# A change to a kernel

A Trainium2 kernel in raw Bass. Each change is traced through the code before it is run; then its result is given, and at the end why.

## The inputs

From the reference program:

~~~python
kernel_name = 'mk_adj_resnorm_d2_adj_r2_0b7c56'
~~~

The reference program's inputs, by name, type and shape:

~~~text
x: float32 [64, 128, 128]
adj: int32 [64, 128, 128]
nodemask: float32 [64, 128]
L0_gnn_W_fwd: float32 [128, 128]
L0_gnn_W_bwd: float32 [128, 128]
L0_gnn_W_loop: float32 [128, 128]
L0_gnn_Wg_fwd: float32 [128, 128]
L0_gnn_Wg_bwd: float32 [128, 128]
L0_gnn_Wg_loop: float32 [128, 128]
L0_gnn_b_fwd: float32 [39, 128]
L0_gnn_b_bwd: float32 [39, 128]
L0_gnn_b_loop: float32 [1, 128]
L0_gnn_bg_fwd: float32 [39, 128]
L0_gnn_bg_bwd: float32 [39, 128]
L0_gnn_bg_loop: float32 [1, 128]
L1_gnn_W: float32 [128, 128]
L1_gnn_a: float32 [256]
~~~

## The kernel

This version passes the check below.

~~~python
import concourse.bass as bass
from concourse import mybir
from contextlib import ExitStack
F32 = mybir.dt.float32
BF16 = mybir.dt.bfloat16
I32 = mybir.dt.int32
ALU = mybir.AluOpType
ACT = mybir.ActivationFunctionType
X_AXIS = mybir.AxisListType.X
B, N, D = 64, 128, 128
G = 4
GROUPS = B // G
RING = 4
AGES = 5
RELATIONS = 39
EPS = 1e-5
SLOPE = 0.2
MASKED = -2.0 ** 126
FLOOR = -1e30
WARM_PRODUCTS = (7, 3)
PARTS = 3
TERMS = PARTS * G * 2
class Group:
    def __init__(self, quad, offset, live=True):
        self.quad, self.offset, self.live = quad, offset, live
        self.slot = offset % RING
        self.half = offset % 2
        self.done = RING * quad + offset + 1
        self.loads = 16 * (quad + offset // RING + 1)
        self.stores = 16 * (2 * quad + offset // 2 + 2)
    def back(self, n):
        return Group(self.quad, self.offset - n)
def steps(engine, quad0, body, after_first=None):
    def step(quad, j, k):
        groups = []
        for age in range(AGES):
            live = k is None or 0 <= k - age < GROUPS
            groups.append(Group(quad, j - age, live))
        body(*groups)
    for k in range(RING):
        step(quad0, k, k)
        if k == 0 and after_first:
            after_first()
    with engine.Fori(quad0 + 1, quad0 + GROUPS // RING) as quad:
        for j in range(RING):
            step(quad, j, None)
    for j in range(AGES - 1):
        step(quad0 + GROUPS // RING, j, GROUPS + j)
def wait_reuse(engine, semaphore, count):
    if not isinstance(count, int) or count > 0:
        engine.wait_ge(semaphore, count)
def gnn_kernel(nc, x_both, adj, loop_weights, loop_biases, w_dir, wT_dir, wgT_dir, rel_bias, att_weights,
               selectors, out):
    extra_dram = nc.dram_tensor("relation_messages", [N, B, D], F32, kind="Internal").ap()
    ctx = ExitStack()
    with ctx:
        def sb(name, shape, dt=F32):
            return ctx.enter_context(nc.sbuf_tensor(name, shape, dt))
        def sem(name):
            return ctx.enter_context(nc.semaphore(name))
        x_sb = sb("x_sb", [128, RING, 2, G, 128])
        adj_sb = sb("adj_sb", [N, RING, G, N], I32)
        extra_sb = sb("extra_sb", [N, RING, G, D])
        gate_sb = sb("gate_sb", [N, 2, G, D])
        vals_sb = sb("vals_sb", [N, 2, G, D])
        one_sb = sb("one_sb", [N, 2, G, N])
        zero_sb = sb("zero_sb", [N, RING, G, N], BF16)
        sum_sb = sb("sum_sb", [N, 2, G, D])
        y_sb = sb("y_sb", [N, RING, G, D])
        stats1 = sb("stats1", [N, 2, G, 6])
        mv1 = sb("mv1", [N, 2, G, 2])
        norm1 = sb("norm1", [N, RING, 2, G])
        yT_sb = sb("yT_sb", [D, 2, G, N])
        wh_sb = sb("wh_sb", [N, RING, G, D + 2])
        parts_sb = sb("parts_sb", [N, 2, PARTS, G, 2], BF16)
        rest_sb = sb("rest_sb", [N, 2, G, 2])
        rows_sb = sb("rows_sb", [TERMS, 2, N], BF16)
        slope_sb = sb("slope_sb", [N, 2, G, N])
        logit_sb = sb("logit_sb", [N, 2, G, N])
        rowmax = sb("rowmax", [N, 2, G])
        negmax = sb("negmax", [N, 2, G])
        e_sb = sb("e_sb", [N, 2, G, N])
        rowsum = sb("rowsum", [N, 2, G])
        safesum = sb("safesum", [N, 2, G])
        y_scale = sb("y_scale", [N, 2, G])
        eT_sb = sb("eT_sb", [N, 2, G, N])
        z_sb = sb("z_sb", [N, 2, G, D])
        stats2 = sb("stats2", [N, 2, G, 6])
        mv2 = sb("mv2", [N, 2, G, 2])
        norm2 = sb("norm2", [N, 2, 5, G])
        out_sb = sb("out_sb", [N, 2, G, D])
        adj_over = sb("adj_over", [N, 2, G, N])
        adj_sum = sb("adj_sum", [N, 2])
        adj_total = sb("adj_total", [N, 1])
        adj_high = sb("adj_high", [N, 1])
        flag_sb = sb("flag_sb", [1, 1], I32)
        ident_bf = sb("ident_bf", [128, 128], BF16)
        masked_ident = sb("masked_ident", [128, 128], BF16)
        sel_f = sb("sel_f", [TERMS, 2, G, N])
        sel = sb("sel", [TERMS, 2, G, N], BF16)
        ones_f = sb("ones_f", [128, 1])
        ones_bf = sb("ones_bf", [128, 128], BF16)
        zeros_f = sb("zeros_f", [128, 128])
        zero_cols = sb("zero_cols", [N, G, 2])
        neg_one = sb("neg_one", [N, 1])
        act_warm = sb("act_warm", [N, 1])
        neg_half = sb("neg_half", [N, G])
        eps_sb = sb("eps_sb", [N, G])
        loop_in = sb("loop_in", [D, 3 * D])
        whg = sb("whg", [D, 2 * D])
        att_in = sb("att_in", [D, 4 * D + 4])
        w1u = sb("w1u", [D, D + 2])
        wdir_sb = sb("wdir_sb", [D, 2, D])
        wgTdir_sb = sb("wgTdir_sb", [D, 2, D])
        whg_dir = sb("whg_dir", [D, 2, 2 * D])
        bias_in = sb("bias_in", [128, 2 * D])
        bias_rest = sb("bias_rest", [128, 2 * D])
        bias_part = sb("bias_part", [128, PARTS, 2 * D], BF16)
        bias_bf = sb("bias_bf", [128, 2 * D], BF16)
        rel_adj = sb("rel_adj", [N, N], I32)
        rel_xT = sb("rel_xT", [D, N])
        rel_adjf = sb("rel_adjf", [N, N])
        rel_adjT = sb("rel_adjT", [N, N])
        rel_hg = sb("rel_hg", [N, 2, 2 * D])
        rel_rows = sb("rel_rows", [N, 2, 2 * D])
        rel_pre = sb("rel_pre", [N, 2, 2 * D])
        rel_gate = sb("rel_gate", [N, 2, D])
        rel_mask = sb("rel_mask", [N, 2, N])
        rel_vals = sb("rel_vals", [N, 2, D])
        rel_id = sb("rel_id", [N, 1])
        rel_out = sb("rel_out", [N, D])
        w_sb, wgT_sb, wT_sb = (loop_in[:, i * D:(i + 1) * D] for i in range(3))
        ident, centre_sb, watt_sb = (att_in[:, i * D:(i + 1) * D] for i in range(3))
        a_sb = att_in[:, 3 * D:3 * D + 2]
        w1u_raw = att_in[:, 3 * D + 2:4 * D + 4]
        def bank(name, free=(512,), dt=F32):
            return ctx.enter_context(nc.psum_tensor(name, [128, *free], dt))
        ps_t0 = bank("ps_t0", (G, 128))
        ps_t1 = bank("ps_t1", (G, 128))
        ps_hg = [bank(f"ps_hg{i}", (2, 256)) for i in range(2)]
        ps_o = bank("ps_o", (G, 128))
        ps_w0 = bank("ps_w0")
        ps_w1 = bank("ps_w1")
        ps_m = bank("ps_m", (G, 128))
        wh_ps = [t[:, 0:2 * (D + 2)].rearrange("p (b d) -> p b d", b=2) for t in (ps_w0, ps_w1)]
        rows_ps = ps_w0[0:TERMS, 384:448].bitcast(BF16)
        logit_ps = ps_w1[:, :].rearrange("p (b d) -> p b d", b=G)
        s_x = [sem(f"x_in{i}") for i in range(RING)]
        s_adj = [sem(f"adj_in{i}") for i in range(RING)]
        s_extra = [sem(f"extra_in{i}") for i in range(RING)]
        s_stored = [sem(f"stored{i}") for i in range(2)]
        s_w0, s_w1 = sem("loop_weights_in"), sem("loop_biases_in")
        s_w2, s_w3 = sem("attention_weights_in"), sem("selectors_in")
        names = ("hg_ready0 hg_ready1 gate_ready0 gate_ready1 vals0_ready vals_ready one_ready zero_ready over_ready total_ready "
                 "o_ready sum_ready y_ready stats1_ready mv1_ready var1_ready rstd1_ready "
                 "yT_ready yT_copied wh_ready0 wh_ready1 wh_copied hi_ready rest_ready mid_ready parts_ready "
                 "rows_ready rows_copied logit_ready slope_ready lrelu_ready rowmax_ready negmax_ready e_ready eT_ready "
                 "eT_copied m_ready safesum_ready y_scale_ready square_ready eps_ready z_ready stats2_ready mv2_ready negmean2_ready var2_ready "
                 "rstd2_ready out_ready")
        s = {name: sem(name) for name in names.split()}
        s_const = sem("constants_ready")
        s_setup_pe = sem("setup_products")
        s_setup_dve = sem("setup_copies")
        s_flag = sem("flag_steps")
        s_dir_in, s_dir_pe, s_dir_dve = sem("dir_weights_in"), sem("dir_products"), sem("dir_copies")
        s_rel_in, s_rel_rows, s_rel_store = sem("rel_in"), sem("rel_rows_in"), sem("rel_stored")
        s_rel_pe, s_rel_dve, s_rel_act = sem("rel_products"), sem("rel_vector"), sem("rel_gates")
        REL_PE = RELATIONS + 5
        REL_DVE = 4 * RELATIONS + 4
        LOOP_COPIES = 8
        block = ctx.enter_context(nc.Block())
        @block.sync
        def _(sp):
            QUADS = GROUPS // RING
            def load(g, first):
                wait_reuse(sp, s["vals_ready"], g.back(RING).done)
                wait_reuse(sp, s["y_ready"], g.back(RING).done)
                wait_reuse(sp, s["zero_ready"], g.back(RING).done)
                wait_reuse(sp, s["one_ready"], g.back(RING).done)
                wait_reuse(sp, s["over_ready"], g.back(RING).done)
                at = RING * (g.quad - first) + g.offset
                sp.dma_start(x_sb[:, g.slot].rearrange("p t b n -> p (t b n)"), x_both[:, bass.ds(at, 1), :])\
                    .then_inc(s_x[g.slot], 16)
                sp.dma_start(adj_sb[:, g.slot], adj[:, bass.ds(at * G, G), :]).then_inc(s_adj[g.slot], 16)
                if first:
                    sp.dma_start(extra_sb[:, g.slot], extra_dram[:, bass.ds(at * G, G), :])\
                        .then_inc(s_extra[g.slot], 16)
            def store(g, first):
                at = RING * (g.quad - first) + g.offset
                sp.wait_ge(s["out_ready"], g.done)
                sp.dma_start(out[:, bass.ds(at * G, G), :], out_sb[:, g.half]).then_inc(s_stored[g.half], 16)
            def run(first):
                load(Group(first, 0), first)
                load(Group(first, 1), first)
                for j in range(RING):
                    load(Group(first, j + 2), first)
                with sp.Fori(first + 1, first + QUADS - 1) as quad:
                    for j in range(RING):
                        load(Group(quad, j + 2), first)
                        store(Group(quad, j - RING), first)
                last = first + QUADS - 1
                for j in range(RING):
                    if j < 2:
                        load(Group(last, j + 2), first)
                    store(Group(last, j - RING), first)
                for j in range(RING):
                    store(Group(last, j), first)
                end = Group(last, RING - 1)
                for g in (end.back(1), end):
                    sp.wait_ge(s_stored[g.half], g.stores)
            for half in s_stored:
                sp.sem_inc(half, 16)
            sp.dma_start(loop_in[:, :], loop_weights).then_inc(s_w0, 16)
            run(0)
            sp.wait_ge(s_flag, 4)
            some = sp.value_load(flag_sb[0:1, 0:1], min_val=0, max_val=N)
            with sp.If(some > 0):
                sp.dma_start(wdir_sb[:, :, :], w_dir).then_inc(s_dir_in, 16)
                sp.dma_start(wgTdir_sb[:, :, :], wgT_dir).then_inc(s_dir_in, 16)
                sp.dma_start(whg_dir[:, :, 0:D], wT_dir).then_inc(s_dir_in, 16)
                with sp.Fori(0, B) as b:
                    group, graph = b // G, b % G
                    wait_reuse(sp, s_rel_store, 16 * b)
                    sp.dma_start(rel_xT[:, :], x_both[:, bass.ds(group, 1), bass.ds(graph * N + G * D, N)])\
                        .then_inc(s_rel_in, 16)
                    sp.dma_start(rel_adj[:, :], adj[:, bass.ds(b, 1), :]).then_inc(s_rel_in, 16)
                    with sp.Fori(0, RELATIONS) as r:
                        sp.wait_ge(s_rel_act, RELATIONS * b + r)
                        sp.wait_ge(s_rel_pe, REL_PE * b + r + 4)
                        sp.dma_start(rel_rows[:, :, :].rearrange("p a d -> p (a d)"),
                                     rel_bias[bass.ds(r, 1), :].broadcast_to([128, 4 * D]))\
                            .then_inc(s_rel_rows, 16)
                    sp.wait_ge(s_rel_dve, REL_DVE * (b + 1))
                    sp.dma_start(extra_dram[:, bass.ds(b, 1), :], rel_out[:, :]).then_inc(s_rel_store, 16)
                sp.wait_ge(s_rel_store, 16 * B)
                run(QUADS)
        @block.tensor
        def _(pe):
            def warm(products):
                for _ in range(products):
                    nc.tensor.matmul(ps_m[:, :, :], ones_bf[:, :], ones_bf[:, :].unsqueeze(1).broadcast_to([128, G, 128]),
                                     start=True, stop=True)
            pe.wait_ge(s_const, 4)
            warm(WARM_PRODUCTS[0])
            pe.wait_ge(s_w0, 16)
            nc.tensor.matmul(ps_o[:, 0, :], w_sb, wgT_sb, start=True, stop=True).then_inc(s_setup_pe, 1)
            warm(WARM_PRODUCTS[1])
            pe.wait_ge(s_w2, 16)
            nc.tensor.matmul(ps_m[:, 0, 0:2], watt_sb, a_sb, start=True, stop=True).then_inc(s_setup_pe, 1)
            pe.wait_ge(s_setup_dve, LOOP_COPIES)
            def attention_weights():
                pe.wait_ge(s_setup_dve, LOOP_COPIES + 2)
                nc.tensor.matmul(ps_m[:, 1:3, :].rearrange("p a b -> p (a b)")[:, 0:D + 2], centre_sb, w1u_raw,
                                 start=True, stop=True).then_inc(s_setup_pe, 1)
            both_biases = bias_bf[0:96, :].unsqueeze(1).broadcast_to([96, 2, 2 * D])
            def h_g(a, p):
                nc.tensor.matmul(ps_hg[p][:, :, :], ones_bf[0:96, :], both_biases, start=True, stop=False)
                for i in range(2):
                    last = nc.tensor.matmul(ps_hg[p][:, i, :], x_sb[:, a.slot, 1, 2 * p + i, :], whg[:, :],
                                            start=False, stop=(i == 1))
                last.then_inc(s[f"hg_ready{p}"], 1)
            def body(a, b, c, d, e):
                if a.live:
                    pe.wait_ge(s_x[a.slot], a.loads)
                    wait_reuse(pe, s["vals0_ready"], b.done)
                    h_g(a, 0)
                if b.live:
                    pe.wait_ge(s["one_ready"], b.done)
                    pe.wait_ge(s["vals_ready"], b.done)
                    wait_reuse(pe, s["y_ready"], c.done)
                    for i in range(G):
                        last = nc.tensor.matmul(ps_o[:, i, :], one_sb[:, b.half, i, :], vals_sb[:, b.half, i, :],
                                                start=True, stop=True)
                    last.then_inc(s["o_ready"], 1)
                if a.live and not d.live:
                    h_g(a, 1)
                if c.live:
                    pe.wait_ge(s["parts_ready"], c.done)
                    pe.wait_ge(s["wh_copied"], c.done)
                    nc.tensor.transpose(rows_ps, parts_sb[:, c.half].rearrange("n p b t -> n (p b t)"),
                                        ident_bf[:, :]).then_inc(s["rows_ready"], 1)
                if d.live:
                    pe.wait_ge(s["e_ready"], d.done)
                    wait_reuse(pe, s["eT_copied"], e.done)
                    for i in range(G):
                        last = nc.tensor.transpose(ps_t1[:, i, :], e_sb[:, d.half, i, :], ident)
                    last.then_inc(s["eT_ready"], 1)
                if c.live:
                    pe.wait_ge(s["zero_ready"], c.done)
                    pe.wait_ge(s["rows_copied"], c.done)
                    nc.tensor.matmul(logit_ps, masked_ident[:, :], zero_sb[:, c.slot], start=True, stop=False)
                    nc.tensor.matmul(logit_ps, rows_sb[:, c.half, :], sel[:, 0], start=False, stop=False)
                    for i in range(G):
                        last = nc.tensor.matmul(logit_ps[:, i, :], sel[:, 1, i, :], rows_sb[:, c.half, :],
                                                start=False, stop=(i == G - 1))
                    last.then_inc(s["logit_ready"], 1)
                if b.live:
                    pe.wait_ge(s["y_ready"], b.done)
                    wait_reuse(pe, s["yT_copied"], c.done)
                    for i in range(G):
                        last = nc.tensor.transpose(ps_t0[:, i, :], y_sb[:, b.slot, i, :], ident)
                    last.then_inc(s["yT_ready"], 1)
                if d.live:
                    pe.wait_ge(s["eT_copied"], d.done)
                    wait_reuse(pe, s["z_ready"], e.done)
                    for i in range(G):
                        last = nc.tensor.matmul(ps_m[:, i, :], eT_sb[:, d.half, i, :], wh_sb[:, d.slot, i, 0:D],
                                                start=True, stop=True)
                    last.then_inc(s["m_ready"], 1)
                if a.live and d.live:
                    h_g(a, 1)
                if b.live:
                    pe.wait_ge(s["yT_copied"], b.done)
                    wait_reuse(pe, s["rows_copied"], c.done)
                    for p in range(2):
                        if p == 1:
                            wait_reuse(pe, s["lrelu_ready"], c.done)
                        for i in range(2):
                            last = nc.tensor.matmul(wh_ps[p][:, i, :], yT_sb[:, b.half, 2 * p + i, :], w1u[:, :],
                                                    start=True, stop=True)
                        last.then_inc(s[f"wh_ready{p}"], 1)
            steps(pe, 0, body, attention_weights)
            pe.wait_ge(s_flag, 2)
            pe.wait_ge(s["yT_copied"], GROUPS)
            nc.tensor.matmul(ps_t0[0:1, 0, 0:1], adj_high[:, :], ones_f[:, :], start=True, stop=True)\
                .then_inc(s_flag, 1)
            pe.wait_ge(s_flag, 4)
            some = pe.value_load(flag_sb[0:1, 0:1], min_val=0, max_val=N)
            with pe.If(some > 0):
                pe.wait_ge(s_dir_in, 48)
                for i in range(2):
                    last = nc.tensor.matmul(ps_o[:, i, :], wdir_sb[:, i, :], wgTdir_sb[:, i, :], start=True, stop=True)
                last.then_inc(s_dir_pe, 1)
                pe.wait_ge(s_dir_dve, 1)
                with pe.Fori(0, B) as b:
                    pe.wait_ge(s_rel_in, 32 * b + 32)
                    pe.wait_ge(s_rel_dve, REL_DVE * b + 1)
                    nc.tensor.transpose(ps_t1[:, 0, :], rel_adjf[:, :], ident).then_inc(s_rel_pe, 1)
                    for i in range(2):
                        nc.tensor.matmul(ps_hg[i][:, 0, :], rel_xT[:, :], whg_dir[:, i, :], start=True, stop=True)\
                            .then_inc(s_rel_pe, 1)
                    nc.tensor.matmul(ps_o[:, 0, :], zeros_f[:, :], zeros_f[:, :], start=True, stop=False)\
                        .then_inc(s_rel_pe, 1)
                    with pe.Fori(0, RELATIONS) as r:
                        pe.wait_ge(s_rel_dve, REL_DVE * b + 4 * r + 7)
                        nc.tensor.matmul(ps_o[:, 0, :], rel_mask[:, 0, :], rel_vals[:, 0, :], start=False, stop=False)
                        nc.tensor.matmul(ps_o[:, 0, :], rel_mask[:, 1, :], rel_vals[:, 1, :], start=False, stop=False)\
                            .then_inc(s_rel_pe, 1)
                    nc.tensor.matmul(ps_o[:, 0, :], zeros_f[:, :], zeros_f[:, :], start=False, stop=True)\
                        .then_inc(s_rel_pe, 1)
                    pe.wait_ge(s_rel_dve, REL_DVE * (b + 1))
                steps(pe, GROUPS // RING, body)
        @block.scalar
        def _(act):
            act.dma_start(bias_in[:, :], loop_biases.broadcast_to([128, 2 * D])).then_inc(s_w1, 16)
            act.dma_start(att_in[:, 0:4 * D + 2], att_weights).then_inc(s_w2, 16)
            act.dma_start(sel_f[:, :, :, :], selectors.rearrange("r (c b n) -> r c b n", c=2, b=G)).then_inc(s_w3, 16)
            act.wait_ge(s_const, 4)
            nc.scalar.activation(act_warm[:, :], neg_one[:, :], ACT.Tanh, scale=0.5)
            def gates(a, p):
                act.wait_ge(s[f"hg_ready{p}"], a.done)
                nc.scalar.activation(gate_sb[:, a.half, 2 * p:2 * p + 2, :], ps_hg[p][:, :, D:2 * D],
                                     ACT.Tanh, scale=0.5).then_inc(s[f"gate_ready{p}"], 1)
            def body(a, b, c, d, e):
                if d.live:
                    act.wait_ge(s["negmax_ready"], d.done)
                    for i in range(G):
                        last = nc.scalar.activation(e_sb[:, d.half, i, :], logit_sb[:, d.half, i, :], ACT.Exp,
                                                    bias=negmax[:, d.half, i:i + 1],
                                                    accum_out=rowsum[:, d.half, i:i + 1])
                    last.then_inc(s["e_ready"], 1)
                if c.live:
                    act.wait_ge(s["rows_ready"], c.done)
                    wait_reuse(act, s["logit_ready"], e.done)
                    nc.scalar.copy(rows_sb[:, c.half, :], rows_ps).then_inc(s["rows_copied"], 1)
                if a.live:
                    wait_reuse(act, s["vals_ready"], c.done)
                    gates(a, 0)
                if d.live:
                    act.wait_ge(s["eT_ready"], d.done)
                    nc.scalar.copy(eT_sb[:, d.half], ps_t1[:, :, :]).then_inc(s["eT_copied"], 1)
                if c.live:
                    act.wait_ge(s["logit_ready"], c.done)
                    wait_reuse(act, s["lrelu_ready"], e.done)
                    nc.scalar.mul(slope_sb[:, c.half], logit_ps, SLOPE).then_inc(s["slope_ready"], 1)
                if b.live:
                    act.wait_ge(s["yT_ready"], b.done)
                    wait_reuse(act, s["wh_ready1"], b.back(2).done)
                    nc.scalar.copy(yT_sb[:, b.half], ps_t0[:, :, :]).then_inc(s["yT_copied"], 1)
                if a.live:
                    if not d.live:
                        gates(a, 1)
                    act.wait_ge(s_adj[a.slot], a.loads)
                    wait_reuse(act, s["total_ready"], c.done)
                    nc.scalar.activation(adj_over[:, a.half], adj_sb[:, a.slot], ACT.Relu, bias=neg_one[:, :],
                                         accum_out=adj_sum[:, a.half:a.half + 1]).then_inc(s["over_ready"], 1)
                if a.live and d.live:
                    gates(a, 1)
                if b.live:
                    act.wait_ge(s["rstd1_ready"], b.done)
                    for i in range(G):
                        if i % 2 == 0:
                            act.wait_ge(s[f"wh_ready{i // 2}"], b.done)
                        last = nc.scalar.mul(wh_sb[:, b.slot, i, :], wh_ps[i // 2][:, i % 2, :],
                                             norm1[:, b.slot, 1, i:i + 1])
                    last.then_inc(s["wh_copied"], 1)
            steps(act, 0, body)
            act.wait_ge(s_flag, 4)
            some = act.value_load(flag_sb[0:1, 0:1], min_val=0, max_val=N)
            with act.If(some > 0):
                with act.Fori(0, B) as b:
                    with act.Fori(0, RELATIONS) as r:
                        act.wait_ge(s_rel_dve, REL_DVE * b + 4 * r + 5)
                        nc.scalar.activation(rel_gate[:, :, :], rel_pre[:, :, D:2 * D], ACT.Tanh, scale=0.5)\
                            .then_inc(s_rel_act, 1)
                steps(act, GROUPS // RING, body)
        @block.vector
        def _(dve):
            nc.vector.memset(bias_bf[:, :], 0.0).then_inc(s_const, 1)
            nc.vector.memset(ones_bf[:, :], 1.0).then_inc(s_const, 1)
            nc.vector.memset(neg_one[:, :], -1.0).then_inc(s_const, 1)
            dve.wait_ge(s_w1, 16)
            nc.vector.tensor_scalar(bias_in[:, 0:D], bias_in[:, 0:D], 0.5, None, ALU.mult).then_inc(s_setup_dve, 1)
            dve.wait_ge(s_setup_dve, 1)
            nc.vector.tensor_copy(bias_part[:, 0, :], bias_in[:, :]).then_inc(s_setup_dve, 1)
            dve.wait_ge(s_setup_dve, 2)
            nc.vector.tensor_tensor(bias_rest[:, :], bias_in[:, :], bias_part[:, 0, :], ALU.subtract)\
                .then_inc(s_setup_dve, 1)
            dve.wait_ge(s_setup_dve, 3)
            nc.vector.tensor_copy(bias_part[:, 1, :], bias_rest[:, :]).then_inc(s_setup_dve, 1)
            dve.wait_ge(s_setup_dve, 4)
            nc.vector.tensor_tensor(bias_part[:, 2, :], bias_rest[:, :], bias_part[:, 1, :], ALU.subtract)\
                .then_inc(s_setup_dve, 1)
            dve.wait_ge(s_setup_dve, 5)
            dve.wait_ge(s_const, 4)
            for part in range(PARTS):
                row = 32 * part
                last = nc.vector.tensor_copy(bias_bf[row:row + 1, :], bias_part[row:row + 1, part, :])
            last.then_inc(s_setup_dve, 1)
            dve.wait_ge(s_w0, 16)
            nc.vector.tensor_scalar(whg[:, 0:D], wT_sb, 0.5, None, ALU.mult).then_inc(s_setup_dve, 1)
            dve.wait_ge(s_setup_pe, 1)
            nc.vector.tensor_copy(whg[:, D:2 * D], ps_o[:, 0, :]).then_inc(s_setup_dve, 1)
            dve.wait_ge(s_w2, 16)
            nc.vector.tensor_copy(ident_bf[:, :], ident)
            nc.vector.tensor_scalar(masked_ident[:, :], ident, MASKED, None, ALU.mult)
            dve.wait_ge(s_w3, 16)
            nc.vector.tensor_copy(sel[:, :, :, :], sel_f[:, :, :, :]).then_inc(s_setup_dve, 1)
            dve.wait_ge(s_setup_pe, 2)
            nc.vector.tensor_copy(w1u_raw[:, D:D + 2], ps_m[:, 0, 0:2]).then_inc(s_setup_dve, 1)
            def attention_weights():
                dve.wait_ge(s_setup_pe, 3)
                nc.vector.tensor_copy(w1u[:, :], ps_m[:, 1:3, :].rearrange("p a b -> p (a b)")[:, 0:D + 2])\
                    .then_inc(s_setup_dve, 1)
            def values(a, p):
                dve.wait_ge(s[f"gate_ready{p}"], a.done)
                return nc.vector.scalar_tensor_tensor(
                    vals_sb[:, a.half, 2 * p:2 * p + 2, :], gate_sb[:, a.half, 2 * p:2 * p + 2, :], 1.0,
                    ps_hg[p][:, :, 0:D], ALU.add, ALU.mult)
            def body(a, b, c, d, e, extra=False):
                if a.live:
                    dve.wait_ge(s_adj[a.slot], a.loads)
                    wait_reuse(dve, s["o_ready"], c.done)
                    nc.vector.tensor_scalar(one_sb[:, a.half], adj_sb[:, a.slot], 1, None, ALU.is_equal)\
                        .then_inc(s["one_ready"], 1)
                    wait_reuse(dve, s["logit_ready"], a.back(RING).done)
                    nc.vector.tensor_scalar(zero_sb[:, a.slot], adj_sb[:, a.slot], 0, None, ALU.is_equal)\
                        .then_inc(s["zero_ready"], 1)
                if e.live:
                    dve.wait_ge(s_const, 4)
                    dve.wait_ge(s["stats2_ready"], e.done)
                    for i in range(G):
                        last = nc.vector.bn_aggr(mv2[:, e.half, i, :], stats2[:, e.half, i, :])
                    last.then_inc(s["mv2_ready"], 1)
                if b.live:
                    dve.wait_ge(s["o_ready"], b.done)
                    messages = ps_o[:, :, :]
                    if extra:
                        dve.wait_ge(s_extra[b.slot], b.loads - 16 * (GROUPS // RING))
                        nc.vector.tensor_tensor(sum_sb[:, b.half], ps_o[:, :, :], extra_sb[:, b.slot], ALU.add)\
                            .then_inc(s["sum_ready"], 1)
                        dve.wait_ge(s["sum_ready"], b.done - GROUPS)
                        messages = sum_sb[:, b.half]
                    nc.vector.scalar_tensor_tensor(y_sb[:, b.slot], messages, 0.0, x_sb[:, b.slot, 0], ALU.max, ALU.add)\
                        .then_inc(s["y_ready"], 1)
                if b.live:
                    dve.wait_ge(s["y_ready"], b.done)
                    for i in range(G):
                        last = nc.vector.bn_stats(stats1[:, b.half, i, :], y_sb[:, b.slot, i, :])
                    last.then_inc(s["stats1_ready"], 1)
                if a.live:
                    values(a, 0).then_inc(s["vals0_ready"], 1)
                if b.live:
                    dve.wait_ge(s_const, 4)
                    dve.wait_ge(s["stats1_ready"], b.done)
                    for i in range(G):
                        last = nc.vector.bn_aggr(mv1[:, b.half, i, :], stats1[:, b.half, i, :])
                    last.then_inc(s["mv1_ready"], 1)
                if c.live:
                    dve.wait_ge(s["slope_ready"], c.done)
                    wait_reuse(dve, s["e_ready"], e.done)
                    nc.vector.tensor_tensor(logit_sb[:, c.half], logit_ps, slope_sb[:, c.half], ALU.max)\
                        .then_inc(s["lrelu_ready"], 1)
                if d.live:
                    dve.wait_ge(s["e_ready"], d.done)
                    if not c.live:
                        dve.wait_ge(s["square_ready"], d.back(2).done)
                    nc.vector.tensor_scalar(safesum[:, d.half, :], rowsum[:, d.half, :], 0.5, None, ALU.max)\
                        .then_inc(s["safesum_ready"], 1)
                if c.live:
                    dve.wait_ge(s["lrelu_ready"], c.done)
                    nc.vector.tensor_reduce(rowmax[:, c.half, :], logit_sb[:, c.half], X_AXIS, ALU.max)\
                        .then_inc(s["rowmax_ready"], 1)
                if d.live:
                    dve.wait_ge(s["safesum_ready"], d.done)
                    dve.wait_ge(s["rstd1_ready"], d.done)
                    nc.vector.tensor_tensor(y_scale[:, d.half, :], safesum[:, d.half, :], norm1[:, d.slot, 1, :], ALU.mult)\
                        .then_inc(s["y_scale_ready"], 1)
                if c.live:
                    dve.wait_ge(s["rowmax_ready"], c.done)
                    nc.vector.tensor_scalar(negmax[:, c.half, :], rowmax[:, c.half, :], FLOOR, -1.0,
                                            ALU.max, ALU.mult).then_inc(s["negmax_ready"], 1)
                if d.live:
                    dve.wait_ge(s["y_scale_ready"], d.done)
                    dve.wait_ge(s["m_ready"], d.done)
                    if not c.live:
                        dve.wait_ge(s["out_ready"], d.back(2).done)
                    for i in range(G):
                        last = nc.vector.scalar_tensor_tensor(z_sb[:, d.half, i, :], y_sb[:, d.slot, i, :],
                                                              y_scale[:, d.half, i:i + 1], ps_m[:, i, :],
                                                              ALU.mult, ALU.add)
                    last.then_inc(s["z_ready"], 1)
                if a.live:
                    values(a, 1).then_inc(s["vals_ready"], 1)
                if d.live:
                    dve.wait_ge(s["z_ready"], d.done)
                    for i in range(G):
                        last = nc.vector.bn_stats(stats2[:, d.half, i, :], z_sb[:, d.half, i, :])
                    last.then_inc(s["stats2_ready"], 1)
            steps(dve, 0, body, attention_weights)
            dve.wait_ge(s["total_ready"], GROUPS)
            nc.vector.memset(ones_f[:, :], 1.0).then_inc(s_flag, 1)
            nc.vector.tensor_scalar(adj_high[:, :], adj_total[:, :], 0.0, None, ALU.is_gt).then_inc(s_flag, 1)
            dve.wait_ge(s_flag, 3)
            nc.vector.tensor_copy(flag_sb[:, :], ps_t0[0:1, 0, 0:1]).then_inc(s_flag, 1)
            dve.wait_ge(s_flag, 4)
            some = dve.value_load(flag_sb[0:1, 0:1], min_val=0, max_val=N)
            with dve.If(some > 0):
                nc.vector.memset(zeros_f[:, :], 0.0)
                dve.wait_ge(s_dir_pe, 1)
                nc.vector.tensor_copy(whg_dir[:, :, D:2 * D], ps_o[:, 0:2, :]).then_inc(s_dir_dve, 1)
                with dve.Fori(0, B) as b:
                    dve.wait_ge(s_rel_in, 32 * b + 32)
                    nc.vector.tensor_copy(rel_adjf[:, :], rel_adj[:, :]).then_inc(s_rel_dve, 1)
                    dve.wait_ge(s_rel_pe, REL_PE * b + 3)
                    nc.vector.tensor_copy(rel_adjT[:, :], ps_t1[:, 0, :])
                    nc.vector.tensor_copy(rel_hg[:, 0, :], ps_hg[0][:, 0, :])
                    nc.vector.tensor_copy(rel_hg[:, 1, :], ps_hg[1][:, 0, :]).then_inc(s_rel_dve, 1)
                    nc.vector.memset(rel_id[:, :], 1.0).then_inc(s_rel_dve, 1)
                    with dve.Fori(0, RELATIONS) as r:
                        dve.wait_ge(s_rel_dve, REL_DVE * b + 4 * r + 3)
                        nc.vector.tensor_scalar(rel_id[:, :], rel_id[:, :], 1.0, None, ALU.add).then_inc(s_rel_dve, 1)
                        dve.wait_ge(s_rel_rows, 16 * (RELATIONS * b + r) + 16)
                        nc.vector.tensor_tensor(rel_pre[:, :, :], rel_hg[:, :, :], rel_rows[:, :, :], ALU.add)\
                            .then_inc(s_rel_dve, 1)
                        dve.wait_ge(s_rel_dve, REL_DVE * b + 4 * r + 5)
                        dve.wait_ge(s_rel_pe, REL_PE * b + r + 4)
                        nc.vector.tensor_scalar(rel_mask[:, 0, :], rel_adjT[:, :], rel_id[:, :], 0.5,
                                                ALU.is_equal, ALU.mult)
                        nc.vector.tensor_scalar(rel_mask[:, 1, :], rel_adjf[:, :], rel_id[:, :], 0.5,
                                                ALU.is_equal, ALU.mult).then_inc(s_rel_dve, 1)
                        dve.wait_ge(s_rel_act, RELATIONS * b + r + 1)
                        nc.vector.scalar_tensor_tensor(rel_vals[:, :, :], rel_gate[:, :, :], 1.0,
                                                       rel_pre[:, :, 0:D], ALU.add, ALU.mult).then_inc(s_rel_dve, 1)
                    dve.wait_ge(s_rel_pe, REL_PE * (b + 1))
                    wait_reuse(dve, s_rel_store, 16 * b)
                    nc.vector.tensor_copy(rel_out[:, :], ps_o[:, 0, :]).then_inc(s_rel_dve, 1)
                def body_extra(a, b, c, d, e):
                    body(a, b, c, d, e, extra=True)
                steps(dve, GROUPS // RING, body_extra)
        @block.gpsimd
        def _(pool):
            nc.gpsimd.memset(neg_half[:, :], -0.5)
            nc.gpsimd.memset(zero_cols[:, :, :], 0.0)
            nc.gpsimd.memset(adj_total[:, :], 0.0)
            nc.gpsimd.memset(eps_sb[:, :], EPS).then_inc(s_const, 1)
            pool.wait_ge(s_const, 4)
            def body(a, b, c, d, e):
                if c.live:
                    e_cols = wh_sb[:, c.slot, :, D:D + 2]
                    pool.wait_ge(s["wh_copied"], c.done)
                    wait_reuse(pool, s["rows_ready"], e.done)
                    nc.gpsimd.tensor_tensor(parts_sb[:, c.half, 0], e_cols, zero_cols[:, :, :], ALU.add)\
                        .then_inc(s["hi_ready"], 1)
                    pool.wait_ge(s["hi_ready"], c.done)
                    nc.gpsimd.tensor_tensor(rest_sb[:, c.half], e_cols, parts_sb[:, c.half, 0], ALU.subtract)\
                        .then_inc(s["rest_ready"], 1)
                    pool.wait_ge(s["rest_ready"], c.done)
                    nc.gpsimd.tensor_tensor(parts_sb[:, c.half, 1], rest_sb[:, c.half], zero_cols[:, :, :], ALU.add)\
                        .then_inc(s["mid_ready"], 1)
                    pool.wait_ge(s["mid_ready"], c.done)
                    nc.gpsimd.tensor_tensor(parts_sb[:, c.half, 2], rest_sb[:, c.half], parts_sb[:, c.half, 1],
                                            ALU.subtract).then_inc(s["parts_ready"], 1)
                if e.live:
                    pool.wait_ge(s_stored[e.half], e.back(2).stores)
                    pool.wait_ge(s["safesum_ready"], e.done)
                    nc.gpsimd.tensor_tensor(norm2[:, e.half, 0, :], safesum[:, e.half, :], safesum[:, e.half, :], ALU.mult)\
                        .then_inc(s["square_ready"], 1)
                    pool.wait_ge(s["square_ready"], e.done)
                    nc.gpsimd.tensor_tensor(norm2[:, e.half, 1, :], norm2[:, e.half, 0, :], eps_sb[:, :], ALU.mult)\
                        .then_inc(s["eps_ready"], 1)
                    pool.wait_ge(s["eps_ready"], e.done)
                    pool.wait_ge(s["mv2_ready"], e.done)
                    nc.gpsimd.tensor_tensor(norm2[:, e.half, 3, :], mv2[:, e.half, :, 1], norm2[:, e.half, 1, :], ALU.add)\
                        .then_inc(s["var2_ready"], 1)
                    nc.gpsimd.tensor_scalar(norm2[:, e.half, 2, :], mv2[:, e.half, :, 0], -1.0, 1.0, ALU.mult, ALU.mult)\
                        .then_inc(s["negmean2_ready"], 1)
                    pool.wait_ge(s["var2_ready"], e.done)
                    nc.gpsimd.tensor_tensor(norm2[:, e.half, 4, :], norm2[:, e.half, 3, :], neg_half[:, :], ALU.pow)\
                        .then_inc(s["rstd2_ready"], 1)
                if b.live:
                    pool.wait_ge(s["mv1_ready"], b.done)
                    nc.gpsimd.tensor_tensor(norm1[:, b.slot, 0, :], mv1[:, b.half, :, 1], eps_sb[:, :], ALU.add)\
                        .then_inc(s["var1_ready"], 1)
                    pool.wait_ge(s["var1_ready"], b.done)
                    nc.gpsimd.tensor_tensor(norm1[:, b.slot, 1, :], norm1[:, b.slot, 0, :], neg_half[:, :], ALU.pow)\
                        .then_inc(s["rstd1_ready"], 1)
                if a.live:
                    pool.wait_ge(s["over_ready"], a.done)
                    wait_reuse(pool, s["total_ready"], b.done)
                    nc.gpsimd.tensor_tensor(adj_total[:, :], adj_total[:, :], adj_sum[:, a.half:a.half + 1], ALU.add)\
                        .then_inc(s["total_ready"], 1)
                if e.live:
                    pool.wait_ge(s_const, 4)
                    pool.wait_ge(s["rstd2_ready"], e.done)
                    pool.wait_ge(s["negmean2_ready"], e.done)
                    for i in range(G):
                        last = nc.gpsimd.tensor_scalar(out_sb[:, e.half, i, :], z_sb[:, e.half, i, :],
                                                       norm2[:, e.half, 2, i:i + 1], norm2[:, e.half, 4, i:i + 1],
                                                       ALU.add, ALU.mult)
                    last.then_inc(s["out_ready"], 1)
            steps(pool, 0, body)
            pool.wait_ge(s_flag, 4)
            some = pool.value_load(flag_sb[0:1, 0:1], min_val=0, max_val=N)
            with pool.If(some > 0):
                steps(pool, GROUPS // RING, body)
def kernel(x, adj, nodemask, L0_gnn_W_fwd, L0_gnn_W_bwd, L0_gnn_W_loop, L0_gnn_Wg_fwd, L0_gnn_Wg_bwd,
           L0_gnn_Wg_loop, L0_gnn_b_fwd, L0_gnn_b_bwd, L0_gnn_b_loop, L0_gnn_bg_fwd, L0_gnn_bg_bwd,
           L0_gnn_bg_loop, L1_gnn_W, L1_gnn_a):
    import numpy as np
    import concourse.bacc as bacc
    from concourse.bass_utils import run_bass_kernel_spmd
    selectors = np.zeros((PARTS, G, 2, 2, G, N), np.float32)
    for b in range(G):
        for which in range(2):
            selectors[:, b, which, which, b, :] = 1.0
    grouped = np.asarray(x).reshape(GROUPS, G, N, D)
    x_both = np.stack([grouped.transpose(2, 0, 1, 3), grouped.transpose(3, 0, 1, 2)], axis=2)
    identity = np.eye(D, dtype=np.float32)
    def beside(*parts):
        return np.concatenate([np.asarray(t) for t in parts], axis=1)
    def stacked(fwd, bwd):
        return np.stack([np.asarray(fwd), np.asarray(bwd)], axis=1)
    arrays = {
        "x_both": x_both.reshape(128, GROUPS, 2 * G * 128), "adj": np.asarray(adj).transpose(1, 0, 2),
        "loop_weights": beside(L0_gnn_W_loop, np.asarray(L0_gnn_Wg_loop).T, np.asarray(L0_gnn_W_loop).T),
        "loop_biases": beside(L0_gnn_b_loop, L0_gnn_bg_loop),
        "w_dir": stacked(L0_gnn_W_fwd, L0_gnn_W_bwd),
        "wT_dir": stacked(np.asarray(L0_gnn_W_fwd).T, np.asarray(L0_gnn_W_bwd).T),
        "wgT_dir": stacked(np.asarray(L0_gnn_Wg_fwd).T, np.asarray(L0_gnn_Wg_bwd).T),
        "rel_bias": beside(L0_gnn_b_fwd, L0_gnn_bg_fwd, L0_gnn_b_bwd, L0_gnn_bg_bwd),
        "att_weights": beside(identity, identity - np.float32(1.0 / D), L1_gnn_W, np.asarray(L1_gnn_a).reshape(2, D).T,
                              np.asarray(L1_gnn_W).T),
        "selectors": selectors.reshape(TERMS, 2 * G * N),
    }
    arrays = {name: np.ascontiguousarray(a) for name, a in arrays.items()}
    nc = bacc.Bacc("TRN2", target_bir_lowering=False, num_devices=1)
    ins = [nc.dram_tensor(name, a.shape, mybir.dt.from_np(a.dtype), kind="ExternalInput").ap()
           for name, a in arrays.items()]
    out = nc.dram_tensor("out", (N, B, D), F32, kind="ExternalOutput").ap()
    gnn_kernel(nc, *ins, out)
    r = run_bass_kernel_spmd(nc, [arrays], core_ids=[0])
    return np.ascontiguousarray(r.results[0]["out"].transpose(1, 0, 2))
~~~

## The check

Each version is built for the chip and then run in the instruction-level simulator with its race detector on. The run must end, and the outputs must be finite and agree with the reference within bounds. A version can fail by a data race, a semaphore race, a deadlock, NaN or inf, wrong values, a read of memory that it has not written, or a refusal by the build. The simulator fills memory that was never written with NaN and refuses most reads of bytes that still belong to an earlier tile.

## Change 1, to the kernel above

~~~diff
--- before.py
+++ after.py
@@ -84,7 +84,7 @@
         safesum = sb("safesum", [N, 2, G])
         y_scale = sb("y_scale", [N, 2, G])
         eT_sb = sb("eT_sb", [N, 2, G, N])
-        z_sb = sb("z_sb", [N, 2, G, D])
+        z_sb = sb("z_sb", [N, RING, G, D])
         stats2 = sb("stats2", [N, 2, G, 6])
         mv2 = sb("mv2", [N, 2, G, 2])
         norm2 = sb("norm2", [N, 2, 5, G])
@@ -526,7 +526,7 @@
                     if not c.live:
                         dve.wait_ge(s["out_ready"], d.back(2).done)
                     for i in range(G):
-                        last = nc.vector.scalar_tensor_tensor(z_sb[:, d.half, i, :], y_sb[:, d.slot, i, :],
+                        last = nc.vector.scalar_tensor_tensor(z_sb[:, d.slot, i, :], y_sb[:, d.slot, i, :],
                                                               y_scale[:, d.half, i:i + 1], ps_m[:, i, :],
                                                               ALU.mult, ALU.add)
                     last.then_inc(s["z_ready"], 1)
@@ -535,7 +535,7 @@
                 if d.live:
                     dve.wait_ge(s["z_ready"], d.done)
                     for i in range(G):
-                        last = nc.vector.bn_stats(stats2[:, d.half, i, :], z_sb[:, d.half, i, :])
+                        last = nc.vector.bn_stats(stats2[:, d.half, i, :], z_sb[:, d.slot, i, :])
                     last.then_inc(s["stats2_ready"], 1)
             steps(dve, 0, body, attention_weights)
             dve.wait_ge(s["total_ready"], GROUPS)
@@ -586,21 +586,6 @@
             nc.gpsimd.memset(eps_sb[:, :], EPS).then_inc(s_const, 1)
             pool.wait_ge(s_const, 4)
             def body(a, b, c, d, e):
-                if c.live:
-                    e_cols = wh_sb[:, c.slot, :, D:D + 2]
-                    pool.wait_ge(s["wh_copied"], c.done)
-                    wait_reuse(pool, s["rows_ready"], e.done)
-                    nc.gpsimd.tensor_tensor(parts_sb[:, c.half, 0], e_cols, zero_cols[:, :, :], ALU.add)\
-                        .then_inc(s["hi_ready"], 1)
-                    pool.wait_ge(s["hi_ready"], c.done)
-                    nc.gpsimd.tensor_tensor(rest_sb[:, c.half], e_cols, parts_sb[:, c.half, 0], ALU.subtract)\
-                        .then_inc(s["rest_ready"], 1)
-                    pool.wait_ge(s["rest_ready"], c.done)
-                    nc.gpsimd.tensor_tensor(parts_sb[:, c.half, 1], rest_sb[:, c.half], zero_cols[:, :, :], ALU.add)\
-                        .then_inc(s["mid_ready"], 1)
-                    pool.wait_ge(s["mid_ready"], c.done)
-                    nc.gpsimd.tensor_tensor(parts_sb[:, c.half, 2], rest_sb[:, c.half], parts_sb[:, c.half, 1],
-                                            ALU.subtract).then_inc(s["parts_ready"], 1)
                 if e.live:
                     pool.wait_ge(s_stored[e.half], e.back(2).stores)
                     pool.wait_ge(s["safesum_ready"], e.done)
@@ -634,8 +619,28 @@
                     pool.wait_ge(s_const, 4)
                     pool.wait_ge(s["rstd2_ready"], e.done)
                     pool.wait_ge(s["negmean2_ready"], e.done)
-                    for i in range(G):
-                        last = nc.gpsimd.tensor_scalar(out_sb[:, e.half, i, :], z_sb[:, e.half, i, :],
+                    for i in range(2):
+                        nc.gpsimd.tensor_scalar(out_sb[:, e.half, i, :], z_sb[:, e.slot, i, :],
+                                                       norm2[:, e.half, 2, i:i + 1], norm2[:, e.half, 4, i:i + 1],
+                                                       ALU.add, ALU.mult)
+                if b.live:
+                    e_cols = wh_sb[:, b.slot, :, D:D + 2]
+                    pool.wait_ge(s["wh_copied"], b.done)
+                    wait_reuse(pool, s["rows_ready"], d.done)
+                    nc.gpsimd.tensor_tensor(parts_sb[:, b.half, 0], e_cols, zero_cols[:, :, :], ALU.add)\
+                        .then_inc(s["hi_ready"], 1)
+                    pool.wait_ge(s["hi_ready"], b.done)
+                    nc.gpsimd.tensor_tensor(rest_sb[:, b.half], e_cols, parts_sb[:, b.half, 0], ALU.subtract)\
+                        .then_inc(s["rest_ready"], 1)
+                    pool.wait_ge(s["rest_ready"], b.done)
+                    nc.gpsimd.tensor_tensor(parts_sb[:, b.half, 1], rest_sb[:, b.half], zero_cols[:, :, :], ALU.add)\
+                        .then_inc(s["mid_ready"], 1)
+                    pool.wait_ge(s["mid_ready"], b.done)
+                    nc.gpsimd.tensor_tensor(parts_sb[:, b.half, 2], rest_sb[:, b.half], parts_sb[:, b.half, 1],
+                                            ALU.subtract).then_inc(s["parts_ready"], 1)
+                if e.live:
+                    for i in range(2, G):
+                        last = nc.gpsimd.tensor_scalar(out_sb[:, e.half, i, :], z_sb[:, e.slot, i, :],
                                                        norm2[:, e.half, 2, i:i + 1], norm2[:, e.half, 4, i:i + 1],
                                                        ALU.add, ALU.mult)
                     last.then_inc(s["out_ready"], 1)
~~~

### Trace

1. The diff, hunk by hunk.
- `z_sb` goes from `[N, 2, G, D]` to `[N, RING, G, D]`.
- Vector's `z_sb` write is indexed by `d.slot` instead of `d.half`; `ps_m`, `y_scale` and `z_ready` stay.
- Vector's `bn_stats` reads `z_sb[:, d.slot]`.
- Pool loses the parts block under `c.live` at the head of the step (`wh_sb`, `parts_sb`, `rest_sb`, `hi/rest/mid/parts_ready`).
- Pool's output loop is split into 0,1 and 2,3, reading `e.slot`; between the halves the parts block runs under `b.live`, with `wh_copied` at `b.done` and `rows_ready` at `d.done`.

2. Space and legality. `z_sb` grows from 4096 to 8192 bytes per partition. The larger tensors are `x_sb` 16384, `wh_sb` 8320, four of 8192 and over a dozen of 4096; the whole lies near 130 KiB. The Trainium skill's SBUF page gives about 208 KiB usable, so it fits. The pool instructions keep their forms and SBUF operands; no PSUM operand reaches that engine.

3. Indices. In trip `quad`, j=0, `e` has offset -4 and slot 0, `d` offset -3 and slot 1, `b` offset -1 and half 1. Group 4 is written by Vector as `d` at step 7 (j=3, offset 0, slot 0) and read by pool as `e` at step 8 (offset -4, slot 0). Writer and reader agree. `bn_stats` uses the writer's own expression.

4. Does pool still make parts once per group? `b` is live for k=1..16, so groups 0..15, 16 increments on each of the four semaphores. Pe waits `parts_ready` at `c.done`: group g at step g+2, produced at pool step g+1. Counts agree: group 0, value 1; group 15, value 16.

5. Is the `parts_sb` reuse wait right? Pool at step k writes group k-1 into its half; the previous occupant is k-3, which is `d`. `wait_reuse(pool, s["rows_ready"], d.done)` waits for its transpose. At k=1 and k=2, `d.done` is -1 and 0, skipped; at k=3 it is 1, set by pe at step 2. In the second run k=1 gives 15 (group 14, same half), correct. `rest_sb` is touched by pool alone, with the `hi`, `rest` and `mid` waits moved along. Closed.

6. Can pool deadlock, now waiting for `wh_copied` of `b` in the same step? Act writes it at the end of step k, after `rstd1_ready` b and `wh_ready0/1` b. `rstd1_ready` b comes from pool's `if b.live` norm1 block, which precedes the moved parts. Pe's wh needs `yT_copied` b, `rows_copied` c and `lrelu_ready` c. These rest on `parts_ready` c, made by pool at step k-1. Vector reaches `lrelu` at step k after `o_ready`, `y_ready` and gates, needing nothing from pool's later half of step k. Act's adj activation needs only `total_ready` c, pool step k-2. No cycle.

7. Do the delayed outputs 2,3 block anyone? SP waits `out_ready` for group k-4 after load k+2, and then issues load k+3. Pool step k needs loads only up to k. At k=4: SP has issued loads 0..5, issues 6 (needs group 2's reuse semaphores), then stores group 0. Pool's step 4 requires x and adj of group 4 at most. Pool's own `s_stored` wait at step k is for group k-6, whose store follows pool step k-2. Tail: at k=16 `b` is 15 and `wh_copied` 16 comes from act's step 16; at k=17..19 there is no parts block. No cycle there.

8. Suspicion: the old early parts block ordered Vector's rewrite of `z_sb` after pool's outputs. Vector at step k waits `slope_ready` c, which follows `logit_ready` c, then `parts_ready` c, now from pool step k-1 between the output halves of group k-5. Outputs 2,3 of k-5 are therefore not covered. Under two halves, group k-3 would overwrite exactly k-5. Under RING slots it overwrites k-7, whose outputs ran wholly in pool step k-3, before those parts. Step 7: group 4 overwrites group 0, output at pool step 4; the wait covers parts of group 5, pool step 6. At k=17, group 14 overwrites 10, output at step 14. At k=18 `c` is dead and `dve.wait_ge(s["out_ready"], d.back(2).done)` waits for group 13, beyond the needed 11. Closed by the larger ring.

9. The other buffers leaning on that same chain must be tested too.
- `safesum`: step k writes k-3 over k-5; pool's square of k-5 is in step k-1's first `e` block, ahead of that step's parts. The slope wait precedes the write. At k=18, `square_ready` of group 13 covers it.
- `mv2`: step k writes k-4 over k-6, read by pool in step k-2's first block. Vector's step k-1 slope wait covers pool parts of step k-2. At k=18, group 14 over 12: step 17's slope for group 15 covers parts from pool step 16, after group 12's reads. At k=19, group 15 over 13: step 18's `out_ready` wait covers it.
- `mv1`: step k writes k-1 over k-3, read by pool norm1 in step k-2, before the parts of step k-2. First case k=3: group 2 over 0; step 2's slope covers parts 0 of pool step 1. Closed.
- `norm1`: pool rewrites the slot of k-5 after `mv1_ready` b; Vector's `y_scale` of k-5 ran at its step k-2, and act's read precedes `wh_copied` k-5. Closed.

10. `wh_sb`: pool's column read of group k-1 follows `wh_copied`; act rewrites that slot four steps later after a new `rstd1_ready`, issued by pool after the read. The pe reads are covered by pe's later `wh_ready`. PSUM banks: pe's waits before `rows_ps` and `logit_ps` (`parts_ready`, `wh_copied` c) are unchanged, so act's read of both `wh_ps` banks still ends first.

11. Output completion: only `i=3` carries `out_ready`; outputs 0,1 now precede four parts instructions. The GPSIMD page says each Q7 core takes its share in sequence, and completion is joined over all cores. Each output row stays on its core, so the last increment covers the earlier rows. `norm2` inputs were awaited before the first half. The `out_sb` reuse wait `s_stored` still stands at the head of the step.

12. Second run, if the flag enters it: z slot 0 holds group 12 until pool step 16, slot 3 group 15 until step 19. Vector writes them again at k=3 and k=6, after slopes resting on parts made by pool's second run, later in pool order than all first-run outputs. Safe.

13. Weighing: the riskiest access is Vector's write of `z_sb[:, d.slot]` against outputs 2,3, which the weaker chain no longer covers at distance two. Four slots restore it, as `z_sb = sb("z_sb", [N, RING, G, D])` and the `slope_ready` chain show. No deadlock or semaphore miscount was found; arithmetic is unchanged. The forecast is a pass.

Verdict before the run: it passes the check (chance of passing: 92 in 100).

### Result

The version passed the check.

## Why change 1 passed

A near version failed with a data race:

~~~text
RaceCondition: Single-core race (core 0)
WRITE(z_sb) without proper synchronization with prior op READ(z_sb) which is Pool instruction #47, but this WRITE is only synchronized with Pool instructions through #46.
Prior Instruction I-3200 :  PL TensorScalarPtr out=[dt.float32@out_sb_set+256:[[1024, 128], [1, 128]]] in=[dt.float32@z_sb_set+256:[[1024, 128], [1, 128]], dt.float32@norm2_set+10:[[40, 128], [1, 1]], dt.float32@norm2_set+18:[[40, 128], [1, 1]]] op0=AluOpType.add reverse0=False op1=AluOpType.mult reverse1=False apply_transpose=False is_tensor_scalar_addr=False is_scalar_tensor_tensor=False is_tensor_tensor_scan=False negate_second_output=False 
[cut]
~~~

From that version to this one (the hunks that bear on the fault; 3 others are left out):

~~~diff
--- before.py
+++ after.py
@@ -85,5 +85,5 @@
         y_scale = sb("y_scale", [N, 2, G])
         eT_sb = sb("eT_sb", [N, 2, G, N])
-        z_sb = sb("z_sb", [N, 2, G, D])
+        z_sb = sb("z_sb", [N, RING, G, D])
         stats2 = sb("stats2", [N, 2, G, 6])
         mv2 = sb("mv2", [N, 2, G, 2])
@@ -527,5 +527,5 @@
                         dve.wait_ge(s["out_ready"], d.back(2).done)
                     for i in range(G):
-                        last = nc.vector.scalar_tensor_tensor(z_sb[:, d.half, i, :], y_sb[:, d.slot, i, :],
+                        last = nc.vector.scalar_tensor_tensor(z_sb[:, d.slot, i, :], y_sb[:, d.slot, i, :],
                                                               y_scale[:, d.half, i:i + 1], ps_m[:, i, :],
                                                               ALU.mult, ALU.add)
@@ -536,5 +536,5 @@
                     dve.wait_ge(s["z_ready"], d.done)
                     for i in range(G):
-                        last = nc.vector.bn_stats(stats2[:, d.half, i, :], z_sb[:, d.half, i, :])
+                        last = nc.vector.bn_stats(stats2[:, d.half, i, :], z_sb[:, d.slot, i, :])
                     last.then_inc(s["stats2_ready"], 1)
             steps(dve, 0, body, attention_weights)
@@ -621,5 +621,5 @@
                     pool.wait_ge(s["negmean2_ready"], e.done)
                     for i in range(2):
-                        nc.gpsimd.tensor_scalar(out_sb[:, e.half, i, :], z_sb[:, e.half, i, :],
+                        nc.gpsimd.tensor_scalar(out_sb[:, e.half, i, :], z_sb[:, e.slot, i, :],
                                                        norm2[:, e.half, 2, i:i + 1], norm2[:, e.half, 4, i:i + 1],
                                                        ALU.add, ALU.mult)
@@ -641,5 +641,5 @@
                 if e.live:
                     for i in range(2, G):
-                        last = nc.gpsimd.tensor_scalar(out_sb[:, e.half, i, :], z_sb[:, e.half, i, :],
+                        last = nc.gpsimd.tensor_scalar(out_sb[:, e.half, i, :], z_sb[:, e.slot, i, :],
                                                        norm2[:, e.half, 2, i:i + 1], norm2[:, e.half, 4, i:i + 1],
                                                        ALU.add, ALU.mult)
~~~

The code decides. The place most likely to break was the write of `z_sb` at step k. It waits for `slope_ready` c, which rests on `logit_ready` and `parts_ready` c. Change 1 issues that parts block in pool step k-1, before outputs 2 and 3 of group k-5. In the kernel before change 1, pool made these parts in step k, after all outputs of k-5, so two halves sufficed.

With `z_sb = sb("z_sb", [N, RING, G, D])` and `d.slot`, group k-3 overwrites k-7. Its outputs ended in program order in pool step k-3, ahead of the parts that the write waits for. At k=18, where `c` is dead, `out_ready` for group 13 covers the needed 11.

The near version has the same split loop but indexes by `d.half` and `e.half`. Its message names a Pool read `z_sb_set+256`, with `norm2_set+10` and `+18`: i=2 of half 0, the first output behind the parts block. "Only synchronized with Pool instructions through #46" fits a wait ending at the parts, the instruction before it. The message prints the reader but not the writer's instruction; the only instruction in the code that writes `z_sb` is Vector's `scalar_tensor_tensor`. The three other hunks are not printed; the diff's heading counts them as not bearing on the fault.

On a chip. No chip run of this version is shown, and a pass in the simulator leaves that open.

The trace in hindsight. The forecast was right. Step 8 decided it: it found that outputs 2 and 3 of k-5 are not covered and that four slots put the overwrite at k-7; the near run shows the first, and the pass bears out the second. Two wordings are wrong and harmless. Step 2: "near 130 KiB" recounts to about 138 KiB, still below 208. Step 6: Act's adj activation "needs only `total_ready` c", but `act.wait_ge(s_adj[a.slot], a.loads)` stands there too, and step 7 checks the loads. The pass settles, for the simulator, the deadlock doubts of steps 6 and 7. Whether this run entered the second run of step 12 is not printed.

To carry over. When a block that another engine's wait rests on is moved earlier in its queue, list every buffer read after the block's new place and check that its reuse distance still ends before that block.
